# A change to a kernel

A Trainium2 kernel in raw Bass. Each change is traced through the code before it is run; then its result is given, and at the end why.

## The inputs

The reference program's inputs, by name, type and shape:

~~~text
x: float32 [8, 128, 512]
ctx_4096: float32 [8, 128, 512]
mask_BxSxS2_bk0: bool [8, 128, 128]
L0_attn_Wq: float32 [4096, 512]
L0_attn_Wk: float32 [1024, 512]
L0_attn_Wv: float32 [1024, 512]
L0_attn_Wo: float32 [512, 4096]
L0_attn_Wg: float32 [4096, 512]
L0_attn_Win: float32 [32, 512]
L0_attn_dt_bias: float32 [32]
L0_attn_A_log_bias: float32 [32]
L0_attn_gnorm_w: float32 [128]
L0_xattn_position_bias: float32 [32, 128, 128]
L0_xattn_ln_weight: float32 [512]
L0_xattn_w_q: float32 [4096, 512]
L0_xattn_w_k: float32 [4096, 512]
L0_xattn_w_v: float32 [4096, 512]
L0_xattn_w_out: float32 [512, 4096]
L0_ffn_gate_w: float32 [16, 512]
L0_ffn_w_gate_up: float32 [16, 256, 512]
L0_ffn_w_down: float32 [16, 512, 128]
L0_ffn_shared_w_gate_up: float32 [1024, 512]
L0_ffn_shared_w_down: float32 [512, 512]
~~~

## The kernel

This version passes the check below. Parts that the changes do not touch are left out, as marked.

~~~python
from contextlib import ExitStack
import concourse.bass as bass
from concourse import mybir
F32 = mybir.dt.float32
F32R = mybir.dt.float32r
BF16 = mybir.dt.bfloat16
I32 = mybir.dt.int32
U8 = mybir.dt.uint8
ALU = mybir.AluOpType
ACT = mybir.ActivationFunctionType
AX_X = mybir.AxisListType.X
P = 128
NB = 8
HID = 512
KT = HID // P
HALF = 512
BPH = HALF // P
HPG = 4
NG = 8
NH = NG * HPG
NEXP = 16
NCOMB = NEXP + HPG
# ... lines 23 to 28 left out
RING = 3
# ... lines 30 to 34 left out
def later(g, b, lag=1):
    return not isinstance(g, int) or NB * g + b >= lag
def before(g, half):
    return (g, 0) if half else (g - 1, 1)
def per_head(column, width=P):
    return column.unsqueeze(2).broadcast_to([column.shape[0], column.shape[1], width])
def heads(tile):
    return tile.rearrange("p (h d) -> p h d", h=HPG)
# ... lines 43 to 70 left out
    dve.wait_ge(n.std_ready, 1)
    dve.reciprocal(n.rs[:, :], n.sd[:, :]).then_inc(n.rstd_ready, 1)
    dve.wait_ge(n.rstd_ready, 1)
def norm_scalar_std(act, n, count=1):
    act.wait_ge(n.var_ready, count)
    act.activation(n.sd[:, :], n.ve[:, :], ACT.Sqrt).then_inc(n.std_ready, 1)
def norm_tensor_turn(pe, n, xn, ident, banks):
    for b in range(NB):
        pe.wait_ge(n.xn_ready, b + 1)
        if b >= 2:
            pe.wait_ge(n.low_ready, b - 1)
        for k in range(KT):
            mm = pe.transpose(banks[b % 2][:, k * P:(k + 1) * P], xn[:, b, k * P:(k + 1) * P], ident[:, :])
        mm.then_inc(n.turned, 1)
def self_attention(nc, ctx, x_res, act_h, act_l, ident, const, w, x_dram):
    def sb(name, shape, dt):
        return ctx.enter_context(nc.sbuf_tensor(name, shape, dt))
    def sem(name):
        return ctx.enter_context(nc.semaphore(name))
    def psum(name):
        return ctx.enter_context(nc.psum_tensor(name, [P, 512], F32))
    QK = (HPG + 1) * P
    raw_a = sb("raw_a", [P, KT, QK], F32)
    raw_b = sb("raw_b", [P, KT, HALF], F32)
    wqk = [sb(f"wqk_{s}", [P, KT, QK], F32R) for s in ("high", "low")]
    wg = [sb(f"wg_{s}", [P, KT, HALF], F32R) for s in ("high", "low")]
    wo = [sb(f"wo_{s}", [P, HPG, HID], F32R) for s in ("high", "low")]
    gnorm = sb("gnorm", [P, 2], F32)
    cos = sb("cos", [P, P], F32)
    sin = sb("sin", [P, P], F32)
    causal = sb("causal", [P, HPG * P], BF16)
    ident_b = sb("ident_b", [P, P], BF16)
    pick = sb("pick", [3 * NH, NH], BF16)
    cum3 = sb("cum3", [3 * NH, NB * P], BF16)
    bias3 = sb("bias3", [3 * NH, NB * P], BF16)
    v_tok = sb("v_tok", [P, NB, NG * P], F32)
    q_t = sb("q_t", [P, 2, HPG, HALF], F32)
# ... lines 108 to 118 stand in the diff
    ps_d, ps_s, ps_y, ps_t, ps_o = (psum(f"ps_{n}") for n in ("decay", "scores", "y", "turn", "out"))
    n = Norm(sb, sem, "self")
    ld_x, ld_c, ld_dt = sem("ld_x"), sem("ld_c"), sem("ld_dt")
    ld_v0, ld_v1, ld_qk, ld_g, ld_o = sem("ld_v0"), sem("ld_v1"), sem("ld_qk"), sem("ld_g"), sem("ld_o")
    zero_ready, const_ready = sem("zero_ready"), sem("const_ready")
    act_wv, dve_wv = sem("act_wv"), sem("dve_wv")
    act_win, dve_win = sem("act_win"), sem("dve_win")
    act_wqk, dve_wqk = sem("act_wqk"), sem("dve_wqk")
    act_wg, dve_wg = sem("act_wg"), sem("dve_wg")
    act_wo, dve_wo = sem("act_wo"), sem("dve_wo")
    pe_dt, dt_step, act_dt = sem("pe_dt"), sem("dt_step"), sem("act_dt")
    pe_v, act_v = sem("pe_v"), sem("act_v")
# ... lines 131 to 137 stand in the diff
    def rows(i):
        return q_t[0:NH, i // 2, 2 * (i % 2):2 * (i % 2) + 2, :].rearrange("p a n -> p (a n)")
    z_row, e_row, dt_row, cum_row = rows(0), rows(1), rows(2), rows(3)
    k_rows = k_t[0:NH, :, :].rearrange("p a n -> p (a n)")
    t_rows = turned_q[0:NH, :, :].rearrange("p a n -> p (a n)")
    piece = prob[0:NH, 0, :].bitcast(BF16)
    head_col = sb("head_col", [NH, 4], F32)
    xn = v_tok[:, :, 0:HID]
    order = [("qk", t) for t in range(FIRST_TILES)]
    for step in range(NB):
        order += [("gate", step)] + [("qk", t) for t in STEP_TILES.get(step, ())]
    def ring_bank(kind, i):
        return proj[order.index((kind, i)) % RING]
    block = ctx.enter_context(nc.Block())
    @block.sync
    def _(sp):
        for b in range(0, NB, 2):
            sp.dma_start(x_res[:, b:b + 2, :], x_dram[b:b + 2].rearrange("b p d -> p b d")).then_inc(ld_x, 16)
        sp.dma_start(ident[:, :], const["ident"]).then_inc(ld_c, 16)
        sp.dma_start(cos[:, :], const["cos"]).then_inc(ld_c, 16)
        sp.dma_start(sin[:, :], const["sin"]).then_inc(ld_c, 16)
        sp.dma_start(decay[:, :], const["causal"]).then_inc(ld_c, 16)
        sp.dma_start(square[0:3 * NH, 0:NH], const["pick"]).then_inc(ld_c, 16)
        sp.dma_start(gnorm[:, 0:1], w["gnorm"]).then_inc(ld_c, 16)
        sp.dma_start(head_col[:, 0:1], w["dt_bias"]).then_inc(ld_c, 16)
        sp.dma_start(head_col[:, 1:2], w["A_log"]).then_inc(ld_c, 16)
        sp.dma_start(win_raw, w["Win"]).then_inc(ld_dt, 16)
        sp.dma_start(raw_a[:, :, 0:HALF], w["Wv"][0]).then_inc(ld_v0, 16)
        sp.wait_ge(dve_win, KT)
        sp.dma_start(raw_b[:, :, :], w["Wv"][1]).then_inc(ld_v1, 16)
        sp.wait_ge(dve_wv, KT)
        sp.dma_start(raw_a[:, :, :], w["Wqk"][0]).then_inc(ld_qk, 16)
        sp.wait_ge(dve_wv, 2 * KT)
        sp.dma_start(raw_b[:, :, :], w["Wg"][0]).then_inc(ld_g, 16)
        def group(g, last):
            sp.wait_ge(dve_wqk, KT * g + KT)
            sp.dma_start(raw_a[:, :, 0:HALF], w["Wo"][bass.ds(g, 1)].rearrange("g p k n -> p (g k) n")).then_inc(ld_o, 16)
            if not last:
                sp.wait_ge(dve_wg, KT * g + KT)
                sp.dma_start(raw_b[:, :, :], w["Wg"][bass.ds(g + 1, 1)].rearrange("g p k n -> p (g k) n")).then_inc(ld_g, 16)
                sp.wait_ge(dve_wo, KT * g + KT)
                sp.dma_start(raw_a[:, :, :], w["Wqk"][bass.ds(g + 1, 1)].rearrange("g p k n -> p (g k) n")).then_inc(ld_qk, 16)
        with sp.Fori(0, NG - 1) as g:
            group(g, False)
        group(NG - 1, True)
    @block.gpsimd
    def _(pool):
        def sine(g, t):
            pool.wait_ge(act_turn, TILES_QK * g + t + 1)
# ... lines 187 to 193 stand in the diff
            for i in range(NEWTON):
                step = 4 * NEWTON * s + 4 * i
                pool.tensor_tensor(t, guess, guess, ALU.mult).then_inc(pool_newton, 1)
                pool.wait_ge(pool_newton, step + 1)
                pool.tensor_tensor(t, t, minus_half, ALU.mult).then_inc(pool_newton, 1)
                pool.wait_ge(pool_newton, step + 2)
                pool.tensor_tensor(t, t, three_halves, ALU.add).then_inc(pool_newton, 1)
# ... lines 201 to 219 stand in the diff
        pool.wait_ge(ld_c, 16 * 8)
        pool.wait_ge(zero_ready, 3)
# ... lines 222 to 228 stand in the diff
        act.wait_ge(ld_dt, 16)
        for k in range(KT):
            act.activation(win[0][:, k, 0:NH], win_raw[:, k, :], ACT.Copy).then_inc(act_win, 1)
        act.wait_ge(ld_v0, 16)
        for k in range(KT):
            act.activation(wg[0][:, k, :], raw_a[:, k, 0:HALF], ACT.Copy).then_inc(act_wv, 1)
        act.wait_ge(ld_v1, 16)
        for k in range(KT):
            act.activation(wo[0][:, k, :], raw_b[:, k, :], ACT.Copy).then_inc(act_wv, 1)
        for b in range(NB):
            act.wait_ge(n.turned, b + 1)
            act.activation(act_h[:, :, b * P:(b + 1) * P], heads([ps_t, ps_o][b % 2][:, :]),
                           ACT.Copy).then_inc(n.high_ready, 1)
        def evacuate_v(i):
            act.wait_ge(pe_v, i + 1)
            act.activation(v_tok[:, i // 2, (i % 2) * HALF:(i % 2 + 1) * HALF], proj[i % RING][:, :],
                           ACT.Copy).then_inc(act_v, 1)
        act.wait_ge(ld_c, 16 * 8)
        act.activation(head_col[:, 2:3], head_col[:, 1:2], ACT.Exp).then_inc(act_dt, 1)
        act.wait_ge(dt_step, 4)
        act.activation(e_row, e_row, ACT.Exp).then_inc(act_dt, 1)
        act.wait_ge(act_dt, 2)
        act.activation(e_row, e_row, ACT.Ln, bias=1.0).then_inc(act_dt, 1)
        act.wait_ge(dt_step, 7)
        act.activation(t_rows, k_rows, ACT.Ln).then_inc(act_dt, 1)
        for i in range(2 * NB):
            evacuate_v(i)
        def split_qk(g, k, first):
            if k == 0:
                act.wait_ge(ld_qk, 16 * g + 16)
                if first:
                    act.wait_ge(pe_dt, 2)
                else:
                    act.wait_ge(pe_qk, TILES_QK * g)
            act.activation(wqk[0][:, k, :], raw_a[:, k, :], ACT.Copy).then_inc(act_wqk, 1)
        def split_g(g, k, first):
            if k == 0:
# ... lines 266 to 280 left out
            act.wait_ge(dve_cos, TILES_QK * g + t + 1)
            if t >= 2 or not first:
                act.wait_ge(dve_rope, TILES_QK * g + t - 1)
            src = ring_bank("qk", t)
            act.activation(turned_q[0:64, t % 2, :], src[64:128, :], ACT.Copy)
            act.activation(turned_q[64:128, t % 2, :], src[0:64, :], ACT.Copy).then_inc(act_turn, 1)
        def square_y(g, b):
            s = NB * g + b
            act.wait_ge(pe_y, s + 1)
            if later(g, b):
                act.wait_ge(dve_ssq, 5 * s - 4)
            act.activation(square[:, :], ps_y[:, :], ACT.Square).then_inc(act_square, 1)
        def high_z(g, b):
            s = NB * g + b
            act.wait_ge(pe_t, s + 1)
            if later(g, b):
                act.wait_ge(pe_o, s)
            act.activation(zt[0][:, :], ps_t[:, :], ACT.Copy).then_inc(act_zt, 1)
        def gate_tanh(g, b):
            s = NB * g + b
            act.wait_ge(pe_g, s + 1)
            if later(g, b):
                act.wait_ge(dve_gate, s)
            act.activation(tanh[:, :], ring_bank("gate", b)[:, :], ACT.Tanh, scale=0.5).then_inc(act_tanh, 1)
        def exp_decay(g, b):
            s = NB * g + b
            act.wait_ge(pe_d, s + 1)
            if later(g, b):
                act.wait_ge(dve_prob, s)
            act.activation(decay[:, :], ps_d[:, :], ACT.Exp).then_inc(act_decay, 1)
        def group(g, first, last):
            for t in range(FIRST_TILES):
                if t == 0 and not first:
                    high_z(g - 1, NB - 3)
                turn(g, t, first)
                if t < KT:
                    split_g(g, t, first)
# ... lines 318 to 334 stand in the diff
                if b >= 4 and not last:
                    split_qk(g + 1, b - 4, False)
        for k in range(KT):
            split_qk(0, k, True)
        group(0, True, False)
        with act.Fori(1, NG - 1) as g:
            group(g, False, False)
        group(NG - 1, False, True)
        high_z(NG - 1, NB - 3)
        square_y(NG - 1, NB - 1)
        high_z(NG - 1, NB - 2)
        high_z(NG - 1, NB - 1)
    @block.vector
    def _(dve):
        dve.wait_ge(ld_x, 16 * NB // 2)
        norm_vector_stats(dve, n, x_res)
        for b in range(NB):
            dve.tensor_scalar(xn[:, b, :], x_res[:, b, :], n.mv[:, b, 0:1], n.rs[:, b:b + 1],
                              ALU.subtract, ALU.mult).then_inc(n.xn_ready, 1)
        for k in range(KT):
            dve.wait_ge(act_win, k + 1)
            dve.tensor_tensor(win[1][:, k, 0:NH], win_raw[:, k, :], win[0][:, k, 0:NH].bitcast(F32),
                              ALU.subtract).then_inc(dve_win, 1)
        dve.wait_ge(ld_c, 16 * 8)
        dve.tensor_copy(causal[:, :], decay[:, :]).then_inc(const_ready, 1)
        dve.tensor_copy(ident_b[:, :], ident[:, :]).then_inc(const_ready, 1)
        dve.tensor_copy(pick[:, :], square[0:3 * NH, 0:NH]).then_inc(const_ready, 1)
        dve.tensor_scalar(gnorm[:, 1:2], gnorm[:, 0:1], 0.5, None, ALU.mult).then_inc(const_ready, 1)
        for k in range(KT):
            dve.wait_ge(act_wv, k + 1)
            dve.tensor_tensor(wg[1][:, k, :], raw_a[:, k, 0:HALF], wg[0][:, k, :].bitcast(F32),
                              ALU.subtract).then_inc(dve_wv, 1)
        for b in range(NB):
            dve.wait_ge(n.high_ready, b + 1)
            cols = slice(b * P, (b + 1) * P)
            dve.tensor_tensor(act_l[:, :, cols], heads([ps_t, ps_o][b % 2][:, :]),
                              act_h[:, :, cols].bitcast(F32), ALU.subtract).then_inc(n.low_ready, 1)
# ... lines 372 to 377 left out
        for half, bank in enumerate((ps_s, ps_y)):
# ... lines 379 to 381 left out
        dve.scalar_tensor_tensor(out=e_row, in0=z_row, scalar=-1.0, in1=z_row, op0=ALU.mult,
# ... lines 383 to 387 left out
        dve.tensor_scalar(head_col[:, 3:4], head_col[:, 2:3], -1.0, None, ALU.mult).then_inc(dt_step, 1)
        dve.wait_ge(dt_step, 6)
        dve.tensor_scalar(k_rows, dt_row, 1e-37, None, ALU.max).then_inc(dt_step, 1)
        dve.tensor_scalar(z_row, dt_row, head_col[:, 3:4], None, ALU.mult).then_inc(dt_step, 1)
        dve.memset(e_row, 1.0).then_inc(dt_step, 1)
        dve.wait_ge(dt_step, 9)
        for b in range(NB):
            dve.tensor_tensor_scan(cum_row[:, b * P:(b + 1) * P], e_row[:, b * P:(b + 1) * P],
                                   z_row[:, b * P:(b + 1) * P], 0.0, ALU.mult, ALU.add).then_inc(dt_step, 1)
# ... lines 397 to 406 left out
                dve.tensor_copy(dst[i * NH:(i + 1) * NH, :], piece).then_inc(dt_step, 1)
                count += 1
                if i < 2:
                    dve.tensor_tensor(src, src, piece, ALU.subtract).then_inc(dt_step, 1)
                    count += 1
        assert count == DT_STEPS
        def low_qk(g, k):
            dve.wait_ge(act_wqk, KT * g + k + 1)
            dve.tensor_tensor(wqk[1][:, k, :], raw_a[:, k, :], wqk[0][:, k, :].bitcast(F32),
                              ALU.subtract).then_inc(dve_wqk, 1)
        def low_g(g, k):
            dve.wait_ge(act_wg, KT * g + k + 1)
            dve.tensor_tensor(wg[1][:, k, :], raw_b[:, k, :], wg[0][:, k, :].bitcast(F32),
                              ALU.subtract).then_inc(dve_wg, 1)
        def low_o(g, k):
            dve.wait_ge(act_wo, KT * g + k + 1)
            dve.scalar_tensor_tensor(out=wo[1][:, k, :], in0=raw_a[:, k, 0:HALF], scalar=gnorm[:, 1:2],
                                     in1=wo[0][:, k, :].bitcast(F32), op0=ALU.mult,
                                     op1=ALU.subtract).then_inc(dve_wo, 1)
        def rope_tile(t):
            half, j = t // FIRST_TILES, t % FIRST_TILES
            return (k_t[:, half, :] if j == 0 else q_t[:, half, j - 1, :]).rearrange("p (b s) -> p b s", b=BPH)
        def cosine(g, t, first):
            dve.wait_ge(pe_qk, TILES_QK * g + t + 1)
            if not first:
                if t == 0:
                    dve.wait_ge(pe_s, NB * g - BPH)
                if t == FIRST_TILES:
                    dve.wait_ge(pe_s, NB * g)
            dve.tensor_tensor(rope_tile(t), ring_bank("qk", t)[:, :].rearrange("p (b s) -> p b s", b=BPH),
                              cos[:, :].unsqueeze(1).broadcast_to([P, BPH, P]), ALU.mult).then_inc(dve_cos, 1)
        def add_sine(g, t):
            dve.wait_ge(pool_sin, TILES_QK * g + t + 1)
            dve.wait_ge(dve_cos, TILES_QK * g + t + 1)
            dve.tensor_tensor(rope_tile(t), rope_tile(t),
                              turned_q[:, t % 2, :].rearrange("p (b s) -> p b s", b=BPH),
                              ALU.add).then_inc(dve_rope, 1)
# ... lines 444 to 452 stand in the diff
            s = NB * g + b
            dve.wait_ge(act_decay, s + 1)
            dve.wait_ge(pe_s, s + 1)
            if later(g, b, 2):
                dve.wait_ge(pe_y, s - 1)
            dve.tensor_tensor(prob[:, b % 2, :], ps_s[:, :], decay[:, :], ALU.mult).then_inc(dve_prob, 1)
        def mean_square(g, b):
            s = NB * g + b
            total, mean, shifted, guess, minus_half = (ssq[:, i, :] for i in (0, 1, 2, 3, 5))
            dve.wait_ge(act_square, s + 1)
# ... lines 463 to 469 stand in the diff
            dve.tensor_scalar(shifted.bitcast(I32), mean.bitcast(I32), 1, None,
                              ALU.logical_shift_right).then_inc(dve_ssq, 1)
            dve.wait_ge(dve_ssq, 5 * s + 4)
            dve.tensor_scalar(guess.bitcast(I32), shifted.bitcast(I32), -1, RSQRT_MAGIC, ALU.mult,
# ... lines 474 to 483 stand in the diff
            dve.tensor_tensor(zt[1][:, :], ps_t[:, :], zt[0][:, :].bitcast(F32), ALU.subtract).then_inc(dve_zt, 1)
        def accumulate(g, b):
            s = NB * g + b
            dve.wait_ge(pe_o, s + 1)
            if later(g, b):
                dve.wait_ge(dve_acc, s)
            dve.tensor_tensor(x_res[:, b, :], x_res[:, b, :], ps_o[:, :], ALU.add).then_inc(dve_acc, 1)
        def group(g, first, last):
            for t in range(FIRST_TILES):
                if t == 0 and not first:
                    low_z(g - 1, NB - 3)
                cosine(g, t, first)
                if t >= 1:
                    add_sine(g, t - 1)
# ... lines 498 to 530 stand in the diff
                    low_o(g, 2 * b - 2)
                    low_o(g, 2 * b - 1)
                if b >= 3:
                    accumulate(g, b - 3)
                if b >= 4 and not last:
                    low_qk(g + 1, b - 4)
        for k in range(KT):
            low_qk(0, k)
        group(0, True, False)
        with dve.Fori(1, NG - 1) as g:
# ... lines 541 to 551 stand in the diff
    @block.tensor
    def _(pe):
        pe.wait_ge(ld_c, 16 * 8)
        norm_tensor_turn(pe, n, xn, ident, [ps_t, ps_o])
        pe.wait_ge(n.low_ready, NB)
        pe.wait_ge(n.high_ready, NB)
        pe.wait_ge(dve_win, KT)
        pe.wait_ge(zero_ready, 3)
        for half, bank in enumerate((ps_s, ps_y)):
            toks = slice(half * HALF, (half + 1) * HALF)
            for k in range(KT):
                mm = product3(pe, bank[:, :], [s[:, k, :] for s in win], (act_h[:, k, toks], act_l[:, k, toks]),
                              k == 0, k == KT - 1)
            mm.then_inc(pe_dt, 1)
        for i in range(2 * NB):
            b, part = i // 2, i % 2
            pe.wait_ge(dve_wv, KT * (part + 1))
            if i >= RING:
                pe.wait_ge(act_v, i - RING + 1)
            for k in range(KT):
                wv = (wg, wo)[part]
                mm = product3(pe, proj[i % RING][:, :],
                              (act_h[:, k, b * P:(b + 1) * P], act_l[:, k, b * P:(b + 1) * P]),
                              (wv[0][:, k, :], wv[1][:, k, :]), k == 0, k == KT - 1)
            mm.then_inc(pe_v, 1)
        def bank_free(g, kind, i, first):
            place = order.index((kind, i)) - RING
            if place < 0:
                if first:
                    return
                g = g - 1
            kind, i = order[place]
            if kind == "qk":
                pe.wait_ge(act_turn, TILES_QK * g + i + 1)
            else:
                pe.wait_ge(dve_gate, NB * g + i + 1)
        def qk_tile(g, t, first):
# ... lines 589 to 594 left out
            for k in range(KT):
                mm = product3(pe, ring_bank("qk", t)[:, :], (wqk[0][:, k, cols], wqk[1][:, k, cols]),
                              (act_h[:, k, toks], act_l[:, k, toks]), k == 0, k == KT - 1)
            mm.then_inc(pe_qk, 1)
        def gate_tile(g, b):
            if b == 0:
                pe.wait_ge(dve_wg, KT * g + KT)
            bank_free(g, "gate", b, False)
            toks = slice(b * P, (b + 1) * P)
            for k in range(KT):
                mm = product3(pe, ring_bank("gate", b)[:, :], (act_h[:, k, toks], act_l[:, k, toks]),
                              (wg[0][:, k, :], wg[1][:, k, :]), k == 0, k == KT - 1)
            mm.then_inc(pe_g, 1)
        def decay_logs(g, b):
            s = NB * g + b
            if later(g, b):
                pe.wait_ge(act_decay, s)
            toks = slice(b * P, (b + 1) * P)
            pe.matmul(ps_d[:, :], ident_b[:, :], causal[:, :], start=True, stop=False, skip_group_check=True)
            pe.matmul(ps_d[:, :], bias3[:, toks],
                      pick[:, bass.ds(g * HPG, HPG)].unsqueeze(2).broadcast_to([3 * NH, HPG, P]),
                      start=False, stop=False, skip_group_check=True)
            for h in range(HPG):
                mm = pe.matmul(ps_d[:, h * P:(h + 1) * P],
                               pick[:, bass.ds(g * HPG + h, 1)].broadcast_to([3 * NH, P]), cum3[:, toks],
                               start=False, stop=h == HPG - 1, skip_group_check=True)
            mm.then_inc(pe_d, 1)
        def scores(g, b):
            s = NB * g + b
            if b % BPH == 0:
                pe.wait_ge(dve_rope, TILES_QK * g + (b // BPH + 1) * FIRST_TILES)
            if later(g, b):
                pe.wait_ge(dve_prob, s)
            half, toks = b // BPH, slice((b % BPH) * P, (b % BPH + 1) * P)
            pe.matmul(ps_s[:, :], k_t[:, half, toks], q_t[:, half, :, toks], start=True, stop=True).then_inc(pe_s, 1)
        def out_y(g, b):
            s = NB * g + b
# ... lines 632 to 648 stand in the diff
            if b == 0:
                pe.wait_ge(dve_wo, KT * g + KT)
            pe.wait_ge(dve_zt, s + 1)
            if later(g, b):
                pe.wait_ge(dve_acc, s)
            for h in range(HPG):
                cols = slice(h * P, (h + 1) * P)
                mm = product3(pe, ps_o[:, :], (zt[0][:, cols], zt[1][:, cols]), (wo[0][:, h, :], wo[1][:, h, :]),
                              h == 0, h == HPG - 1)
            mm.then_inc(pe_o, 1)
        def group(g, first):
            for t in range(FIRST_TILES):
                qk_tile(g, t, first)
                if t == 1 and not first:
# ... lines 663 to 683 stand in the diff
        pe.wait_ge(const_ready, 4)
        pe.wait_ge(dt_step, DT_STEPS)
        group(0, True)
        with pe.Fori(1, NG) as g:
            group(g, False)
        project(NG - 1, NB - 3)
        out_y(NG - 1, NB - 1)
        turn_z(NG - 1, NB - 2)
        project(NG - 1, NB - 2)
        turn_z(NG - 1, NB - 1)
        project(NG - 1, NB - 1)
def cross_attention(nc, ctx, x_res, act_h, act_l, ident, const, w, context, mask):
    def sb(name, shape, dt):
        return ctx.enter_context(nc.sbuf_tensor(f"x_{name}", shape, dt))
    def sem(name):
        return ctx.enter_context(nc.semaphore(f"x_{name}"))
    def psum(name):
        return ctx.enter_context(nc.psum_tensor(f"x_ps_{name}", [P, 512], F32))
    raw_a = sb("raw_a", [P, KT, HALF], F32)
    raw_b = sb("raw_b", [P, KT, HALF], F32)
    wk, wq, wv, wo = ([sb(f"w{m}_{s}", [P, KT, HALF], F32R) for s in ("high", "low")] for m in "kqvo")
    ctx_h = sb("ctx_high", [P, KT, NB * P], F32R)
    ctx_l = sb("ctx_low", [P, KT, NB * P], F32R)
    ln_w = sb("ln_w", [P, KT], F32)
    ident_b = sb("ident_b", [P, P], BF16)
    mask_words = sb("mask_words", [P, NB, P // 4], I32)
    bar = sb("bar", [P, NB, P], BF16)
    pos = sb("pos", [P, HPG, P], F32)
    kqv = sb("kqv", [P, 3 * HPG, HALF], F32)
    k_t, q_t, v_tok = (kqv[:, i * HPG:(i + 1) * HPG, :] for i in range(3))
    h_tok = kqv[:, 0:NB, :]
    score = sb("score", [P, 3, HALF], F32)
    prob_t = sb("prob_t", [P, HALF], F32)
    at = [sb(f"at_{s}", [P, HALF], F32R) for s in ("high", "low")]
    top, total, inverse = (sb(name, [P, HPG], F32) for name in ("top", "total", "inverse"))
    neg_top, row_sum = (sb(name, [P, 2, HPG], F32) for name in ("neg_top", "row_sum"))
    ssq = sb("ssq", [P, 4, NB], F32)
    proj = [psum(f"proj{i}") for i in range(RING)]
    ps_s, ps_t, ps_y, ps_o = (psum(s) for s in ("scores", "turn", "y", "out"))
# ... lines 723 to 733 left out
    pe_s, pe_t, pe_y, pe_o = sem("pe_s"), sem("pe_t"), sem("pe_y"), sem("pe_o")
# ... lines 735 to 737 left out
    TILES = 2 * HPG
# ... lines 739 to 742 left out
    def any_later(g, half, b, lag=1):
        return later(g, BPH * half + b, lag)
# ... lines 745 to 774 left out
    def _(pool):
        def normalise(g, b):
            s = NB * g + b
            pool.wait_ge(dve_inv, 2 * s + 2)
            tile = heads(score[:, b % BPH % 3, :])
            pool.tensor_tensor(tile, tile, per_head(inverse[:, :]), ALU.mult).then_inc(pool_norm, 1)
# ... lines 781 to 784 left out
    def _(act):
# ... lines 786 to 810 left out
        def step(g, half, k, last=True):
            scored, _, _, _, out = parts(k)
            s0 = NB * g + BPH * half
            if out is not None:
                act.wait_ge(pe_y, s0 + out + 1)
                if any_later(g, half, out):
                    act.wait_ge(pe_o, s0 + out)
                act.activation(at[0][:, :], ps_y[:, :], ACT.Copy).then_inc(act_at, 1)
# ... lines 819 to 850 left out
        for b in range(NB):
            act.wait_ge(n.turned, b + 1)
            act.activation(act_h[:, :, b * P:(b + 1) * P], heads([ps_t, ps_o][b % 2][:, :]),
# ... lines 854 to 864 left out
    def _(dve):
        norm_vector_stats(dve, n, x_res)
        for b in range(NB):
            dve.tensor_scalar(h_tok[:, b, :], x_res[:, b, :], n.mv[:, b, 0:1], n.rs[:, b:b + 1],
                              ALU.subtract, ALU.mult).then_inc(h_ready, 1)
# ... lines 870 to 879 left out
        dve.tensor_scalar(ssq[:, 1, :], ssq[:, 0, :], 1.0 / HID, EPS, ALU.mult, ALU.add).then_inc(rms_step, 1)
# ... lines 881 to 884 left out
        for b in range(NB):
            dve.tensor_scalar(h_tok[:, b, :], h_tok[:, b, :], ssq[:, 3, b:b + 1], None,
                              ALU.mult).then_inc(n.xn_ready, 1)
        dve.tensor_copy(ident_b[:, :], ident[:, :]).then_inc(const_ready, 1)
        dve.wait_ge(ld_mask, 16)
        dve.tensor_scalar(bar[:, :, :], mask_words[:, :, :].bitcast(U8), -1.0, -NEG, ALU.add, ALU.mult).then_inc(const_ready, 1)
        dve.wait_ge(ld_c, 16)
        def low(m, g, k):
            dve.wait_ge(act_w[m], KT * g + k + 1)
            if m == "q":
                dve.scalar_tensor_tensor(out=wq[1][:, k, :], in0=raw_b[:, k, :], scalar=ln_w[:, k:k + 1],
                                         in1=wq[0][:, k, :].bitcast(F32), op0=ALU.mult,
# ... lines 897 to 900 left out
        def step(g, half, k, last=True):
            scored, inverted, turned, _, out = parts(k)
            s0 = NB * g + BPH * half
            if out is not None:
                dve.wait_ge(act_at, s0 + out + 1)
                dve.tensor_tensor(at[1][:, :], ps_y[:, :], at[0][:, :].bitcast(F32), ALU.subtract).then_inc(dve_at, 1)
            if scored is not None:
# ... lines 908 to 912 left out
                if scored == 3 or any_later(g, half, 0):
                    dve.wait_ge(pe_t, s0 + (1 if scored == 3 else 0))
# ... lines 915 to 917 left out
                dve.tensor_reduce(top[:, :], heads(tile), AX_X, ALU.max).then_inc(dve_max, 1)
# ... lines 919 to 921 left out
                dve.tensor_scalar(neg_top[:, scored % 2, :], top[:, :], 0.1 * NEG, -1.0, ALU.max,
                                  ALU.mult).then_inc(dve_max, 1)
# ... lines 924 to 938 left out
            if turned is not None:
                s = s0 + turned
                dve.wait_ge(pe_t, s + 1)
                if any_later(g, half, turned):
                    dve.wait_ge(pe_y, s)
                dve.tensor_copy(prob_t[:, :], ps_t[:, :]).then_inc(dve_pt, 1)
# ... lines 945 to 966 left out
        for b in range(NB):
            dve.wait_ge(n.high_ready, b + 1)
            cols = slice(b * P, (b + 1) * P)
            dve.tensor_tensor(act_l[:, :, cols], heads([ps_t, ps_o][b % 2][:, :]),
# ... lines 971 to 981 left out
    def _(pe):
        norm_tensor_turn(pe, n, h_tok, ident, [ps_t, ps_o])
# ... lines 984 to 991 left out
        def tile(g, half, t):
# ... lines 993 to 999 left out
            for k in range(KT):
                mm = product3(pe, proj[t % RING][:, :], (wm[0][:, k, cols], wm[1][:, k, cols]),
                              (rhs[0][:, k, toks], rhs[1][:, k, toks]), k == 0, k == KT - 1)
            mm.then_inc(pe_pr, 1)
        def v_tile(g, half, b):
# ... lines 1005 to 1008 left out
            for k in range(KT):
                mm = product3(pe, proj[(TILES + b) % RING][:, :], (ctx_h[:, k, toks], ctx_l[:, k, toks]),
                              (wv[0][:, k, :], wv[1][:, k, :]), k == 0, k == KT - 1)
            mm.then_inc(pe_pr, 1)
        def step(g, half, k):
            scored, _, turned, mixed, out = parts(k)
            u, s0 = 2 * g + half, NB * g + BPH * half
            if scored is not None:
# ... lines 1017 to 1025 left out
                for h in range(HPG):
                    mm = pe.matmul(ps_s[:, h * P:(h + 1) * P], q_t[:, h, toks], k_t[:, h, toks],
                                   start=False, stop=h == HPG - 1, skip_group_check=True)
                mm.then_inc(pe_s, 1)
            if turned is not None:
# ... lines 1031 to 1034 left out
                for h in range(HPG):
                    cols = slice(h * P, (h + 1) * P)
                    mm = pe.transpose(ps_t[:, cols], score[:, turned % 3, cols], ident[:, :])
                mm.then_inc(pe_t, 1)
            if out is not None:
# ... lines 1040 to 1045 left out
                for h in range(HPG):
                    cols = slice(h * P, (h + 1) * P)
                    mm = product3(pe, ps_o[:, :], (at[0][:, cols], at[1][:, cols]), (wo[0][:, h, :], wo[1][:, h, :]),
                                  h == 0, h == HPG - 1)
                mm.then_inc(pe_o, 1)
            if mixed is not None:
# ... lines 1052 to 1056 left out
                for h in range(HPG):
                    cols = slice(h * P, (h + 1) * P)
                    mm = pe.matmul(ps_y[:, cols], v_tok[:, mixed, cols], prob_t[:, cols], start=True, stop=True)
                mm.then_inc(pe_y, 1)
# ... lines 1061 to 1074 left out
def experts(nc, ctx, x_res, act_h, act_l, ident, const, w, out_dram):
    def sb(name, shape, dt):
        return ctx.enter_context(nc.sbuf_tensor(f"m_{name}", shape, dt))
    def sem(name):
        return ctx.enter_context(nc.semaphore(f"m_{name}"))
    def psum(name):
        return ctx.enter_context(nc.psum_tensor(f"m_ps_{name}", [P, 512], F32))
# ... lines 1082 to 1096 left out
        sb(s, [P, NB, NEXP], F32) for s in ("logit", "prob", "rest", "hit", "first_hit", "second_hit", "weigh"))
# ... lines 1098 to 1112 left out
    act_silu, dve_weighed, dve_z, act_zh, pool_zl, dve_acc = (sem("act_silu"), sem("dve_weighed"), sem("dve_z"),
# ... lines 1114 to 1161 left out
    def _(act):
# ... lines 1163 to 1181 left out
        for b in range(NB):
            act.wait_ge(n.turned, b + 1)
            act.activation(act_h[:, :, b * P:(b + 1) * P], heads(ps_o[b % 2][:, :]),
# ... lines 1185 to 1187 left out
        def high_z(p, parity, j):
            s = STEPS * p + j
            toks = slice((j % 2) * HALF, (j % 2 + 1) * HALF)
            act.wait_ge(dve_z, s + 1)
# ... lines 1192 to 1194 left out
        def body(p, parity, first, last):
            for j in range(STEPS):
# ... lines 1197 to 1202 left out
                if not at_start(p, j, 2):
                    act.wait_ge(dve_z, s - 1)
# ... lines 1205 to 1212 left out
    def _(dve):
        norm_vector_stats(dve, n, x_res)
        for b in range(NB):
            dve.tensor_scalar(xn[:, b, :], x_res[:, b, :], n.mv[:, b, 0:1], n.rs[:, b:b + 1],
                              ALU.subtract, ALU.mult).then_inc(n.xn_ready, 1)
# ... lines 1218 to 1232 left out
        for b in range(NB):
            dve.wait_ge(n.high_ready, b + 1)
            cols = slice(b * P, (b + 1) * P)
            dve.tensor_tensor(act_l[:, :, cols], heads(ps_o[b % 2][:, :]),
# ... lines 1237 to 1243 left out
        top, total, inverse, v1, key1, v2, key2, both = (col[:, i, :] for i in range(8))
# ... lines 1245 to 1256 left out
        done(dve.tensor_tensor(prob[:, :, :], prob[:, :, :], spread(inverse), ALU.mult))
        left_over = prob
        for best, key, one in ((v1, key1, first_hit), (v2, key2, second_hit)):
# ... lines 1260 to 1264 left out
            done(dve.tensor_tensor(hit[:, :, :], hit[:, :, :], ordered, ALU.mult))
# ... lines 1266 to 1269 left out
            if best is v1:
                dve.wait_ge(route, count[0])
                done(dve.scalar_tensor_tensor(out=rest[:, :, :], in0=one[:, :, :], scalar=-2.0, in1=prob[:, :, :],
                                              op0=ALU.mult, op1=ALU.add))
# ... lines 1274 to 1278 left out
        done(dve.tensor_tensor(weigh[:, :, :], weigh[:, :, :], prob[:, :, :], ALU.mult))
# ... lines 1280 to 1282 left out
        done(dve.tensor_tensor(comb[:, :, 0:NEXP], weigh[:, :, :], spread(both), ALU.mult))
# ... lines 1284 to 1296 left out
        def body(p, parity, first, last):
            for j in range(STEPS):
# ... lines 1299 to 1302 left out
                dve.tensor_tensor(tile, tile, ps_c[:, :], ALU.mult).then_inc(dve_weighed, 1)
# ... lines 1304 to 1307 left out
                dve.tensor_tensor(z[:, j % 2, :], tile, ps_u[j % 2][:, :], ALU.mult).then_inc(dve_z, 1)
# ... lines 1309 to 1325 left out
    def _(pe):
        norm_tensor_turn(pe, n, xn, ident, ps_o)
# ... lines 1328 to 1330 left out
        for b in range(NB):
            toks = slice(b * P, (b + 1) * P)
            for k in range(KT):
                mm = product3(pe, ps_c[:, b * NEXP:(b + 1) * NEXP], (act_h[:, k, toks], act_l[:, k, toks]),
                              (router[0][:, k, :], router[1][:, k, :]), k == 0, k == KT - 1)
        mm.then_inc(pe_logit, 1)
        def gate_up(p, parity, j, which):
            s = STEPS * p + j
            bank, used, made = ((ps_g, act_silu, pe_g), (ps_u, dve_z, pe_u))[which]
# ... lines 1340 to 1345 left out
            for k in range(KT):
                mm = product3(pe, bank[j % 2][:, :], (wgu[0][:, parity, k, cols], wgu[1][:, parity, k, cols]),
                              (act_h[:, k, toks], act_l[:, k, toks]), k == 0, k == KT - 1)
            mm.then_inc(made, 1)
# ... lines 1350 to 1355 left out
        def down(p, parity, b):
# ... lines 1357 to 1363 left out
            for e in range(2):
                mm = product3(pe, ps_o[b % 2][:, :], (zt[0][:, parity, e, toks], zt[1][:, parity, e, toks]),
                              (wd[0][:, parity, e, :], wd[1][:, parity, e, :]), e == 0, e == 1)
            mm.then_inc(pe_o, 1)
# ... lines 1368 to 1377 left out
        def turn_weights():
            pe.wait_ge(route, ROUTE_STEPS)
            for b in range(NB):
                mm = pe.transpose(ps_o[b // BPH][0:NCOMB, (b % BPH) * P:(b % BPH + 1) * P], comb[:, b, :], ident[:, :])
            mm.then_inc(pe_comb, 1)
# ... lines 1383 to 1387 left out
def decoder_layer(nc, x, context, mask, out, const, w):
    with ExitStack() as ctx:
        x_res = ctx.enter_context(nc.sbuf_tensor("x_res", [P, NB, HID], F32))
        act_h = ctx.enter_context(nc.sbuf_tensor("act_high", [P, KT, NB * P], F32R))
        act_l = ctx.enter_context(nc.sbuf_tensor("act_low", [P, KT, NB * P], F32R))
        ident = ctx.enter_context(nc.sbuf_tensor("ident", [P, P], F32))
        with ExitStack() as phase:
            self_attention(nc, phase, x_res, act_h, act_l, ident, const, w, x)
        with ExitStack() as phase:
            cross_attention(nc, phase, x_res, act_h, act_l, ident, const, w, context, mask)
        with ExitStack() as phase:
            experts(nc, phase, x_res, act_h, act_l, ident, const, w, out)
def _lay_out(inputs):
# ... lines 1401 to 1433 left out
    const = {
        "ident": np.eye(P, dtype=np.float32),
# ... lines 1436 to 1461 left out
~~~

## The check

Each version is built for the chip and then run in the instruction-level simulator with its race detector on. The run must end, and the outputs must be finite and agree with the reference within bounds. A version can fail by a data race, a semaphore race, a deadlock, NaN or inf, wrong values, a read of memory that it has not written, or a refusal by the build. The simulator fills memory that was never written with NaN and refuses most reads of bytes that still belong to an earlier tile.

## Change 1, to the kernel above

~~~diff
--- before.py
+++ after.py
@@ -108,11 +108,11 @@
     k_t = sb("k_t", [P, 2, HALF], F32)
     turned_q = sb("turned_q", [P, 2, HALF], F32)
     tanh = sb("tanh", [P, HALF], F32)
-    gate = sb("gate", [P, 3, HALF], F32)
+    gate = sb("gate", [P, 2, HALF], F32)
     decay = sb("decay", [P, HALF], F32)
     prob = sb("prob", [P, 2, HALF], F32)
     square = sb("square", [P, HALF], F32)
-    z = sb("z", [P, HALF], F32)
+    z = sb("z", [P, 2, HALF], F32)
     zt = [sb(f"zt_{s}", [P, HALF], F32R) for s in ("high", "low")]
     ssq = sb("ssq", [P, 8, HPG], F32)
     proj = [psum(f"ps_proj{i}") for i in range(RING)]
@@ -131,7 +131,7 @@
     pe_qk, pe_g, pe_d, pe_s, pe_y, pe_t, pe_o = (sem(f"pe_{s}") for s in ("qk", "g", "d", "s", "y", "t", "o"))
     dve_cos, act_turn, pool_sin, dve_rope = sem("dve_cos"), sem("act_turn"), sem("pool_sin"), sem("dve_rope")
     act_tanh, dve_gate, act_decay, dve_prob = sem("act_tanh"), sem("dve_gate"), sem("act_decay"), sem("dve_prob")
-    act_square, dve_ssq, pool_newton, pool_gate = sem("act_square"), sem("dve_ssq"), sem("pool_newton"), sem("pool_gate")
+    act_square, dve_ssq, pool_newton, pool_z = sem("act_square"), sem("dve_ssq"), sem("pool_newton"), sem("pool_z")
     dve_z, act_zt, dve_zt, dve_acc = sem("dve_z"), sem("act_zt"), sem("dve_zt"), sem("dve_acc")
     win_raw = raw_b[:, :, 0:NH]
     win = [wqk[s][:, :, 0:P] for s in (0, 1)]
@@ -187,7 +187,7 @@
             tile = turned_q[:, t % 2, :].rearrange("p (b s) -> p b s", b=BPH)
             pool.tensor_tensor(tile, tile, sin[:, :].unsqueeze(1).broadcast_to([P, BPH, P]),
                                ALU.mult).then_inc(pool_sin, 1)
-        def rstd_and_gate(g, b):
+        def normalise_z(g, b):
             s = NB * g + b
             guess, t, minus_half, three_halves = (ssq[:, i, :] for i in (3, 4, 5, 6))
             pool.wait_ge(dve_ssq, 5 * s + 5)
@@ -201,19 +201,19 @@
                 pool.wait_ge(pool_newton, step + 3)
                 pool.tensor_tensor(guess, guess, t, ALU.mult).then_inc(pool_newton, 1)
                 pool.wait_ge(pool_newton, step + 4)
-            pool.wait_ge(dve_gate, s + 1)
-            pool.tensor_tensor(heads(gate[:, b % 3, :]), heads(gate[:, b % 3, :]), per_head(guess),
-                               ALU.mult).then_inc(pool_gate, 1)
+            pool.wait_ge(dve_z, s + 1)
+            pool.tensor_tensor(heads(z[:, b % 2, :]), heads(z[:, b % 2, :]), per_head(guess),
+                               ALU.mult).then_inc(pool_z, 1)
         def group(g, first):
             for t in range(FIRST_TILES):
                 sine(g, t)
                 if t == 1 and not first:
-                    rstd_and_gate(g - 1, NB - 1)
+                    normalise_z(g - 1, NB - 1)
             for b in range(NB):
+                if b >= 1:
+                    normalise_z(g, b - 1)
                 for t in STEP_TILES.get(b, ()):
                     sine(g, t)
-                if b >= 1:
-                    rstd_and_gate(g, b - 1)
         pool.memset(ssq[:, 6, :], 1.5).then_inc(zero_ready, 1)
         for part in win:
             pool.memset(part[:, :, NH:P].bitcast(F32), 0.0).then_inc(zero_ready, 1)
@@ -222,7 +222,7 @@
         group(0, True)
         with pool.Fori(1, NG) as g:
             group(g, False)
-        rstd_and_gate(NG - 1, NB - 1)
+        normalise_z(NG - 1, NB - 1)
     @block.scalar
     def _(act):
         norm_scalar_std(act, n)
@@ -318,17 +318,17 @@
                 if t == 1 and not first:
                     square_y(g - 1, NB - 1)
                     high_z(g - 1, NB - 2)
-                if t == 3 and not first:
+                if t == 4 and not first:
                     high_z(g - 1, NB - 1)
             for b in range(NB):
                 if b >= 3:
                     high_z(g, b - 3)
                 gate_tanh(g, b)
                 exp_decay(g, b)
+                if b >= 1:
+                    square_y(g, b - 1)
                 for t in STEP_TILES.get(b, ()):
                     turn(g, t, first)
-                if b >= 1:
-                    square_y(g, b - 1)
                 if b in (1, 2):
                     split_o(g, 2 * b - 2, first)
                     split_o(g, 2 * b - 1, first)
@@ -444,9 +444,9 @@
         def gate_silu(g, b):
             s = NB * g + b
             dve.wait_ge(act_tanh, s + 1)
-            if b >= 3 or later(g, 0):
-                dve.wait_ge(dve_z, NB * g + max(b - 2, 0))
-            dve.scalar_tensor_tensor(out=gate[:, b % 3, :], in0=tanh[:, :], scalar=1.0,
+            if later(g, b, 2):
+                dve.wait_ge(dve_z, s - 1)
+            dve.scalar_tensor_tensor(out=gate[:, b % 2, :], in0=tanh[:, :], scalar=1.0,
                                      in1=ring_bank("gate", b)[:, :], op0=ALU.add,
                                      op1=ALU.mult).then_inc(dve_gate, 1)
         def decayed(g, b):
@@ -463,7 +463,7 @@
             dve.tensor_reduce(total, heads(square[:, :]), AX_X, ALU.add).then_inc(dve_ssq, 1)
             dve.wait_ge(dve_ssq, 5 * s + 1)
             if later(g, b):
-                dve.wait_ge(pool_gate, s)
+                dve.wait_ge(pool_z, s)
             dve.tensor_scalar(mean, total, 1.0 / P, EPS, ALU.mult, ALU.add).then_inc(dve_ssq, 1)
             dve.tensor_scalar(minus_half, total, -0.5 / P, -0.5 * EPS, ALU.mult, ALU.add).then_inc(dve_ssq, 1)
             dve.wait_ge(dve_ssq, 5 * s + 2)
@@ -474,10 +474,10 @@
                               ALU.add).then_inc(dve_ssq, 1)
         def gated(g, b):
             s = NB * g + b
-            dve.wait_ge(pool_gate, s + 1)
-            if later(g, b):
-                dve.wait_ge(pe_t, s)
-            dve.tensor_tensor(z[:, :], ps_y[:, :], gate[:, b % 3, :], ALU.mult).then_inc(dve_z, 1)
+            dve.wait_ge(pe_y, s + 1)
+            if later(g, b, 2):
+                dve.wait_ge(pe_t, s - 1)
+            dve.tensor_tensor(z[:, b % 2, :], ps_y[:, :], gate[:, b % 2, :], ALU.mult).then_inc(dve_z, 1)
         def low_z(g, b):
             s = NB * g + b
             dve.wait_ge(act_zt, s + 1)
@@ -498,33 +498,31 @@
                 if t < KT:
                     low_g(g, t)
                 if not first:
-                    if t == 0:
-                        gated(g - 1, NB - 2)
                     if t == 1:
                         accumulate(g - 1, NB - 3)
+                        gated(g - 1, NB - 1)
                         mean_square(g - 1, NB - 1)
                         low_z(g - 1, NB - 2)
-                    if t == 3:
+                    if t == 4:
                         accumulate(g - 1, NB - 2)
-                        gated(g - 1, NB - 1)
-                        low_z(g - 1, NB - 1)
             add_sine(g, FIRST_TILES - 1)
+            if not first:
+                low_z(g - 1, NB - 1)
             for b in range(NB):
                 tiles = STEP_TILES.get(b, ())
                 if b >= 3:
                     low_z(g, b - 3)
                 gate_silu(g, b)
                 decayed(g, b)
+                if b >= 1:
+                    gated(g, b - 1)
+                    mean_square(g, b - 1)
                 for t in tiles:
                     cosine(g, t, first)
                     if t != tiles[0]:
                         add_sine(g, t - 1)
                 if b == 0 and not first:
                     accumulate(g - 1, NB - 1)
-                if b >= 2:
-                    gated(g, b - 2)
-                if b >= 1:
-                    mean_square(g, b - 1)
                 if tiles:
                     add_sine(g, tiles[-1])
                 if b in (1, 2):
@@ -541,11 +539,10 @@
             group(g, False, False)
         group(NG - 1, False, True)
         low_z(NG - 1, NB - 3)
-        gated(NG - 1, NB - 2)
+        gated(NG - 1, NB - 1)
         mean_square(NG - 1, NB - 1)
         accumulate(NG - 1, NB - 3)
         low_z(NG - 1, NB - 2)
-        gated(NG - 1, NB - 1)
         accumulate(NG - 1, NB - 2)
         low_z(NG - 1, NB - 1)
         accumulate(NG - 1, NB - 1)
@@ -632,17 +629,18 @@
             pe.wait_ge(dve_prob, s + 1)
             if later(g, b):
                 pe.wait_ge(dve_z, s)
+                pe.wait_ge(act_square, s)
             for h in range(HPG):
                 mm = pe.matmul(ps_y[:, h * P:(h + 1) * P], prob[:, b % 2, h * P:(h + 1) * P],
                                v_tok[:, b, bass.ds(g * P, P)], start=True, stop=True)
             mm.then_inc(pe_y, 1)
         def turn_z(g, b):
             s = NB * g + b
-            pe.wait_ge(dve_z, s + 1)
+            pe.wait_ge(pool_z, s + 1)
             if later(g, b):
                 pe.wait_ge(dve_zt, s)
             for h in range(HPG):
-                mm = pe.transpose(ps_t[:, h * P:(h + 1) * P], z[:, h * P:(h + 1) * P], ident[:, :])
+                mm = pe.transpose(ps_t[:, h * P:(h + 1) * P], z[:, b % 2, h * P:(h + 1) * P], ident[:, :])
             mm.then_inc(pe_t, 1)
         def project(g, b):
             s = NB * g + b
@@ -663,21 +661,21 @@
                     project(g - 1, NB - 3)
                     out_y(g - 1, NB - 1)
                     turn_z(g - 1, NB - 2)
-                if t == 3 and not first:
+                if t == 4 and not first:
                     project(g - 1, NB - 2)
                     turn_z(g - 1, NB - 1)
             for b in range(NB):
                 gate_tile(g, b)
                 decay_logs(g, b)
                 scores(g, b)
+                if b >= 1:
+                    out_y(g, b - 1)
                 for t in STEP_TILES.get(b, ()):
                     qk_tile(g, t, first)
                 if b == 0 and not first:
                     project(g - 1, NB - 1)
                 if b >= 3:
                     project(g, b - 3)
-                if b >= 1:
-                    out_y(g, b - 1)
                 if b >= 2:
                     turn_z(g, b - 2)
         pe.wait_ge(act_v, 2 * NB)
~~~

### Trace

1. Hunks in order.
- `gate` goes from 3 to 2 slots, and `z` from one slot to `[P, 2, HALF]`.
- Semaphore `pool_gate` is replaced by `pool_z`.
- Pool: `rstd_and_gate` becomes `normalise_z`, which multiplies `z[:, b % 2, :]` instead of `gate`, waits on `dve_z` instead of `dve_gate`, and moves ahead of that step's `sine` calls. The tail call is renamed.
- ACT: `square_y(g, b - 1)` moves before the `turn` tiles, and the last `high_z` of a group moves from t == 3 to t == 4.
- DVE: `gate_silu` uses `b % 2` and a new wait. `mean_square` waits on `pool_z`. `gated` waits on `pe_y` instead of `pool_gate`, and is called for `b - 1` ahead of `mean_square`. The boundary and tail calls are rearranged.
- PE: `out_y` gains `wait_ge(act_square, s)`, `turn_z` waits on `pool_z` and reads `z[:, b % 2]`, and `out_y`, `project` and `turn_z` change places.

2. Space and operand legality. `gate` loses 2048 bytes per partition and `z` gains 2048, so the net is zero. `normalise_z` has Pool operands `z` and `ssq`, both in SBUF, so the ban on GpSimd in PSUM is not touched. `gated` takes one PSUM input and one SBUF input, which VectorE allows. This is legal.

3. Can `gated(s)` read `gate` before `gate_silu(s)` has written it? The old path through `dve_gate` and `pool_gate` is gone. The new wait is `pe_y >= s + 1`. `out_y(s)` first waits `dve_prob >= s + 1`, which `decayed(s)` increments, and `decayed(s)` stands behind `gate_silu(s)` in the strict FIFO of VectorE. A full PE round trip therefore separates write and read. Slot reuse: `gate_silu(s)` waits `dve_z >= s - 1`, the completion of `gated(s-2)`. At s = 2 that is 1, at s = 9 it is 8. NB = 8 is even, so parity carries over between groups. Closed by `dve.wait_ge(dve_z, s - 1)`.

4. `z` slots. `gated(s)` writes slot s % 2 after `pe_t >= s - 1`, so `turn_z(s-2)` has read it. `normalise_z(s)` waits `dve_z >= s + 1`, and `turn_z(s)` waits `pool_z >= s + 1`. At s = 0 and 1 nothing needs waiting for; at s = 2 the wait is 1; at s = 63 it is 62. Every access to a slot is ordered.

5. `ssq`. Pool reads `guess` and `minus_half` after `dve_ssq >= 5s + 5`. `mean_square(s)` waits `pool_z >= s` before the printed `mean` and `minus_half` instructions, and `guess` comes later still, so trip s - 1 has been consumed. `pool_z` has one increment per trip and a single producer. The semaphore counts are consistent.

6. Is there a cycle? In a middle step b = 4, DVE does `gate_silu(4)`, `decayed(4)`, `gated(3)`, `mean_square(3)`. PE does gate, decay, scores, then `out_y(3)`, which needs `dve_prob` of 3, `dve_z` of 2 and `act_square` of 2, all issued in step 3. `turn_z(2)` needs `normalise_z(2)`, which needs only `mean_square(2)` and `gated(2)`. `gated(3)` needs `turn_z(1)`, placed at the end of PE step 3.
At the boundary, t == 1, PE reaches `out_y(7)` after `qk_tile(1)`; DVE reaches `gated(7)` after `cosine(1)` and `add_sine(0)`; Pool reaches `normalise_z(7)` after `sine(1)`. At t == 4, `turn_z(7)` can proceed, and `high_z(7)` and then `low_z(7)` follow. No cycle is visible. The tile order inside left-out lines is not needed for this.

7. Bank `ps_y` against the next write. `out_y(s)` now waits both `dve_z >= s` and `act_square >= s`, covering the DVE and ACT readers of trip s - 1. Write against reads is ordered.

8. Bank `ps_y`, its two readers against each other. ACT: `square_y(s)` waits `act.wait_ge(pe_y, s + 1)` and, later, `dve_ssq >= 5s - 4`, then reads all of `ps_y[:, :]`. DVE: `gated(s)` waits `pe_y >= s + 1` and `pe_t >= s - 1`, then reads all of `ps_y[:, :]`. Does anything order the two? Before, `gated` waited `pool_gate >= s + 1`, Pool waited `dve_ssq >= 5s + 5`, and `mean_square` waited `act_square >= s + 1`: the ACT read finished first. That chain is removed.

9. Search for a replacement edge, at s = 0. ACT in step 1 runs `exp_decay(0,1)` and then `square_y(0,0)`. DVE in step 1 runs `decayed(0,1)`, which waits `act_decay >= 2`; that increment comes before `square_y`, so it does not cover it. `gated(0,0)` then waits only `pe_y >= 1`. `mean_square(0,0)`, which waits `act_square >= 1`, stands after `gated`. In the other direction, `square_y(0,0)` waits nothing that `gated(0,0)` increments. For s = 4, `dve_ssq >= 16` is the reduce of trip 3, ahead of `gated(4)` as well. The boundary and the tail have the same shape: `gated(7)` precedes `mean_square(7)`. So the same `pe_y` increment releases both reads, on all 128 partitions of one bank.

10. Does read against read matter? The Trainium skill's PSUM page says that two different engines in one bank and quadrant at the same time raise `PSUM_COLLISION`, a ScalarE read with a VectorE read included, with wrong data for the readers. The kernel's other banks with both readers keep them apart: ACT `turn` waits `dve_cos` before copying the ring bank `cosine` reads, though it writes different data; `gate_silu` waits `act_tanh`; `low_z` waits `act_zt`. Only `ps_y` has now lost that separation.

11. Weighing. Buffers, counts and progress hold up. The unordered ACT and DVE reads of `ps_y` arise in the first step with b = 1 and in every later trip, and they are likely to overlap because one increment frees both. The forecast is a PSUM bank conflict reported as a race. The remaining doubt is whether the detector treats two reads as a conflict.

Verdict before the run: it fails with a data race (chance of passing: 17 in 100).

### Result

The version failed with a data race.

~~~text
PsumBankConflict: PSUM bank conflict (core 0): Activation READ(ps_y) and the earlier DVE READ(ps_y) both use PSUM bank 5, partitions 0-31, and nothing orders them: the earlier instruction is DVE instruction #109 and engine Activation is only synchronized with DVE instructions through #105.
Prior Instruction I-1702 : DVE TensorTensor wait:S[pe_y]>=1 out=[dt.float32@z_set:[[1024, 128], [1, 512]]] in=[dt.float32@ps_y_set:[[512, 128], [1, 512]], dt.float32@gate_set:[[1024, 128], [1, 512]]] op=AluOpType.mult  update:S[dve_z]++1
Current Instruction I-997 : ACT Activation wait:S[pe_y]>=1 out=[dt.float32@square_set:[[512, 128], [1, 512]]] in=[dt.float32@ps_y_set:[[512, 128], [1, 512]], 0, 1, 0] func=ActivationFunctionType.Square  update:S[act_square]++1
~~~

## Trying a fix

Steps 8 and 9 found it: DVE #109 is `gated(0, 0)`, released by `pe_y` >= 1; the Activation Square waits on the same count, while Activation is synchronized only through DVE #105. A repair must make `gated` wait for its trip's `act_square` increment.

~~~diff
--- before.py
+++ after.py
@@ -476,4 +476,5 @@
             s = NB * g + b
             dve.wait_ge(pe_y, s + 1)
+            dve.wait_ge(act_square, s + 1)
             if later(g, b, 2):
                 dve.wait_ge(pe_t, s - 1)
~~~

The wait puts the Square read of each trip before the `gated` read, in steps, boundary and tail alike. `square_y(s)` needs only `pe_y` of its trip and the reduce of trip s - 1, never `gated(s)`, and `mean_square(s)` already waited for the same count directly afterwards, so no cycle appears. No space changes. The remaining risk is a fault in the left-out lines or one that the first conflict hid. Chance of passing: 91 in 100.

The patched version passed the check.

The run confirms that one added wait in `gated` removes the conflict and that the version runs to its end with right values; it was not run on a chip. The patch cures the fault and gives up only the overlap of the two reads of one trip. The wait is not the only possible repair, as "must" above says: calling `mean_square(s)` ahead of `gated(s)`, or letting `square_y(s)` wait `dve_z >= s + 1`, would also order the two reads, as read from the code; neither was run. Left redundant, as read from the code: `pe.wait_ge(act_square, s)` in `out_y` and `dve.wait_ge(pe_y, s + 1)` in `gated`.

## Why change 1 failed

In the passing kernel `mean_square(s)`, which waits `act_square >= s + 1`, stood ahead of `gated(s)` on VectorE, so that wait already put the Square read first. The chain through Pool, `pool_gate >= s + 1` and `dve_ssq >= 5s + 5`, led back to the same wait. The change swapped the wait in `gated` and also moved `gated(s)` ahead of `mean_square(s)`, and so lost both.

The rule stands on the Trainium skill's PSUM page: two engines in one bank and quadrant at the same time collide, reads against reads included. A chip whose reads overlap would raise `PSUM_COLLISION`, and readers mostly get wrong data.

The trace in hindsight. Steps 8 and 9 decided it: they found the removed `pool_gate` chain, saw that `mean_square` now stands after `gated`, and searched both directions for a replacement edge. Recounted: `5 * s - 4` at s = 4 is 16, the first `dve_ssq` increment of trip 3; `gated(3)` waits `pe_t >= 2`, which `turn_z(1)` supplies. The open doubt of step 11, whether two reads count as a conflict, is settled for the checker: they do. Step 6 on progress could not be settled by the failing run; the patched version keeps the same call order and ran to its end.

To carry over. When a change swaps a consumer's wait for another semaphore, or moves the consumer ahead of a call on its own engine that held a wait, list every ordering the old waits carried, including ACT and VectorE both reading one PSUM bank, and check that something still separates those two reads.
